# A change to a kernel

A Trainium2 kernel in raw Bass. Each change is traced through the code before it is run; then its result is given, and at the end why.

## The inputs

From the reference program:

~~~python
kernel_name = 'mk_vit_tower_d1_tok_img768_r4_93bbf6'
~~~

The reference program's inputs, by name, type and shape:

~~~text
x: float32 [64, 3, 224, 224]
L0_tok_W: float32 [192, 768]
L0_tok_b: float32 [192]
L0_attn_e: float32 [2, 512, 192]
L0_attn_p: float32 [2, 512, 192]
L0_attn_ln_w: float32 [192]
L0_attn_W_qk: float32 [12, 192]
L0_attn_W_o: float32 [192, 2304]
L0_attn_wte: float32 [50257, 192]
L0_ffn_gate_w: float32 [8, 192]
L0_ffn_w13: float32 [8, 1024, 192]
L0_ffn_w2: float32 [8, 192, 512]
L0_ffn_norm_w: float32 [8, 192]
~~~

## The kernel

This version passes the check below. Parts that the changes do not touch are left out, as marked.

~~~python
from contextlib import ExitStack
import concourse.bass as bass
from concourse import mybir
F32, F16, BF16 = mybir.dt.float32, mybir.dt.float16, mybir.dt.bfloat16
I32, U32 = mybir.dt.int32, mybir.dt.uint32
ALU, ACT, AX = mybir.AluOpType, mybir.ActivationFunctionType, mybir.AxisListType
IMAGES, CH, SIDE, PATCH = 64, 3, 224, 16
GRID = SIDE // PATCH
TOK = GRID * GRID
R = TOK // 2
E = 192
HEADS, PAIRS = 12, 6
VOCAB = 50257
N = IMAGES * TOK
EXPERTS, HID = 8, 512
CAP = -(-5 * 2 * N // (4 * EXPERTS))
SLOTS = EXPERTS * CAP
CHUNK = 5 * R
PER_EXPERT = CAP // CHUNK
CHUNKS = EXPERTS * PER_EXPERT
ROW = E + 4
META_N, META_SLOT, META_W = E, E + 1, E + 2
BIG = float(1 << 20)
QS = 64.0
PS = 2.0 ** 14
OS = 2.0 ** -5
WOS = 2.0 ** 8
ATT = 1.0 / (PS * OS * WOS)
W13S, W2S = 16.0, 16.0
SC = 1.0 / (QS * float(E) ** 0.5)
assert CAP % CHUNK == 0 and PER_EXPERT == 8
TOK_STEPS = [4, 4, 4, 4]
WROWS = 14
WCHUNKS = VOCAB // 128 // WROWS
WREST = VOCAB - WCHUNKS * WROWS * 128
XCOLS = SIDE - 8
class At:
    def __init__(self, half, par):
        self.half, self.par, self.t = half, par, 2 * half + par
    def shift(self, k):
        p = self.par + k
        return At(self.half + p // 2, p % 2)
def head_at(at, h):
    return at.shift(h // HEADS), h % HEADS
def build(nc, x, tok_W, tok_b, ln_w, W_qk, W_o, wte, gate_w, w13, w2, norm_w, out):
    ctx = ExitStack()
    with ctx:
        def sb(name, shape, dt=F32):
            return ctx.enter_context(nc.sbuf_tensor(name, shape, dt))
        def sem(name):
            return ctx.enter_context(nc.semaphore(name))
        SUM = nc.dram_tensor("SUM", (N + CHUNK, E), F32).ap()
        BUF = nc.dram_tensor("BUF", (SLOTS, ROW), F32).ap()
        id32 = sb("id32", [128, 128])
        id16 = sb("id16", [128, 128], F16)
        idbf = sb("idbf", [R, R], BF16)
        maskbf = sb("maskbf", [R, R], BF16)
        before = sb("before", [R, R], F16)
        ones16 = sb("ones16", [R, R], F16)
        ones32 = sb("ones32", [128, R])
        halfneg = sb("halfneg", [R, 4])
        iota8 = sb("iota8", [R, EXPERTS])
        iotai = sb("iotai", [R, 16], I32)
        limit = sb("limit", [R, EXPERTS])
        base = sb("base", [R, EXPERTS])
# ... lines 66 to 82 left out
        X = sb("X", [128, GRID * SIDE + 2 * 8 * TOK])
# ... lines 84 to 91 left out
        V = sb("V", [R, 2, 2, 2, 320], F16)
        xT = sb("xT", [128, 2, 2, TOK])
        XT = sb("XT", [128, 2, 2, 2, TOK], F16)
        L = sb("L", [128, 3, 3, TOK], F16)
        P = sb("P", [R, 4, 3 * R])
# ... lines 97 to 100 left out
        PT = sb("PT", [R, 2, 2, 2, 3 * R], F16)
        OT = sb("OT", [128, 2, 2, 3, TOK], F16)
# ... lines 103 to 141 left out
        banks = ctx.enter_context(nc.psum_tensor("banks", [128, 8, 512], F32))
        pT, pOA, pOB, pPJ, pSTG, pACC = (banks[:, b, :] for b in range(2, 8))
        LG, CU = 400, 416
# ... lines 145 to 226 left out
        a_lo = sem("a_lo")
        u13_done = sem("u13_done")
        u13_hi = sem("u13_hi")
        u13_lo = sem("u13_lo")
        u2_done = sem("u2_done")
        u2_hi = sem("u2_hi")
        u2_lo = sem("u2_lo")
        y_done = sem("y_done")
        y_ev = sem("y_ev")
        first_done = sem("first_done")
        meta_step = sem("meta_step")
        meta_ready = sem("meta_ready")
        y_out = [sem(f"y_out{i}") for i in range(2)]
        out_done = sem("out_done")
        block = ctx.enter_context(nc.Block())
        def heads(at, h):
            a, k = head_at(at, h)
            return HEADS * a.t + k + 1
        def pairs(at, q):
            a = at.shift(q // PAIRS)
            return PAIRS * a.t + q % PAIRS + 1
        def wait(eng, s, n):
            if not (isinstance(n, int) and n <= 0):
                eng.wait_ge(s, n)
        def wait_first(eng, s, n):
            if not isinstance(n, int):
                n = eng.to_reg(n)
                eng.wait_ge(c_ready, 1)
            wait(eng, s, n)
        def over_steps(eng, step):
            step(At(-1, 1), True, False, False, False)
            step(At(0, 0), True, True, False, False)
            step(At(0, 1), True, True, True, False)
            with eng.Fori(1, IMAGES // 2 - 1) as j:
                for par in (0, 1):
                    step(At(j, par), True, True, True, True)
            last = IMAGES // 2 - 1
            step(At(last, 0), True, True, True, True)
            step(At(last, 1), False, True, True, True)
            step(At(last + 1, 0), False, False, True, True)
            step(At(last + 1, 1), False, False, False, True)
        def over_chunks(eng, chunk):
            def expert(e, pe, last):
                with eng.Fori(0, PER_EXPERT // 2 - 1) as i:
                    for pc in (0, 1):
                        chunk(e * PER_EXPERT + 2 * i + pc, pc, i, e, pe, pe, not last)
                i = PER_EXPERT // 2 - 1
                for pc in (0, 1):
                    nxt = pe if pc == 0 else (None if last else 1 - pe)
                    chunk(e * PER_EXPERT + 2 * i + pc, pc, i, e, pe, nxt, not last)
            with eng.Fori(0, EXPERTS // 2 - 1) as ep:
                expert(2 * ep, 0, False)
                expert(2 * ep + 1, 1, False)
            expert(EXPERTS - 2, 0, False)
            expert(EXPERTS - 1, 1, True)
        @block.sync
        def _(sp):
            def load_x(at):
                wait_first(sp, x_al, 9 * at.t)
                for half in (0, 1):
                    src = x[bass.ds(at.t, 1), :, :, 8 * half:8 * half + XCOLS].rearrange("o c h w -> (o c h) w")
                    src = src.rearrange("(m g r) w -> g r m w", g=3, r=PATCH)
                    for g in range(3):
                        sp.dma_start(X[32 * g + half:32 * g + 32:2, 0:GRID * SIDE].rearrange("p (m w) -> p m w", w=SIDE)[:, :, 0:XCOLS],
                                     src[g]).then_inc(x_in, 16)
            def load_wte(k):
                if k >= 3:
                    sp.wait_ge(w_red, k - 2)
                n = WROWS * 128
                sp.dma_start(stream[:, k % 3, :], wte[k * n:(k + 1) * n, :].rearrange("(p r) e -> p (r e)", p=128)
                             ).then_inc(w_in[k % 3], 16)
            sp.dma_start(small[0:EXPERTS, 0, 0:E], gate_w).then_inc(small_in, 16)
            sp.dma_start(small[0:EXPERTS, 1, 0:E], norm_w).then_inc(small_in, 16)
            sp.dma_start(small[0:EXPERTS, 1, E:256], norm_w[:, 128:E]).then_inc(small_in, 16)
            sp.dma_start(small[0:HEADS, 2, 0:E], W_qk).then_inc(small_in, 16)
            sp.dma_start(small[0:HEADS, 2, E:256], W_qk[:, 128:E]).then_inc(small_in, 16)
            sp.dma_start(btok[:], tok_b.rearrange("(o e) -> o e", o=1).to_broadcast([R, E])).then_inc(bc_in, 16)
            sp.dma_start(lnw[:], ln_w.rearrange("(o e) -> o e", o=1).to_broadcast([R, E])).then_inc(bc_in, 16)
            sp.dma_start(raw[:, 0:768], tok_W[0:128, :]).then_inc(raw_in, 16)
            sp.dma_start(raw2[:, 0:768], tok_W[128:E, :]).then_inc(raw2_in, 16)
            load_x(At(0, 0))
            load_wte(0)
            load_wte(1)
            load_wte(2)
            sp.wait_ge(pt_done, 17)
            for r, lo, hi in ((raw, 0, 128), (raw2, 128, E)):
                src = W_o[lo:hi, :].rearrange("p (h e) -> p h e", h=HEADS)
                for col, a, b in ((0, 0, 128), (HEADS * 128, 128, E)):
                    sp.dma_start(r[:, col:col + HEADS * (b - a)].rearrange("p (h e) -> p h e", h=HEADS), src[:, :, a:b]
                                 ).then_inc(wo_in, 16)
            for k in range(3, WCHUNKS):
                load_wte(k)
            sp.wait_ge(w_red, WCHUNKS - 2)
            sp.dma_start(stream[0:WREST, WCHUNKS % 3, 0:E], wte[WCHUNKS * WROWS * 128:VOCAB, :]).then_inc(w_in[WCHUNKS % 3], 16)
            sp.wait_ge(fill_ready, 1)
            def empty_slots(first, last):
                for k in range(first, last):
                    sp.dma_start(BUF[k * CHUNK:(k + 1) * CHUNK, :].rearrange("(p r) c -> p r c", p=R), empty[:]
                                 ).then_inc(empty_out, 16)
            def step(at, nxt, main, prev, prev2):
                if nxt:
                    a = at.shift(2)
                    if not (isinstance(a.t, int) and a.t >= IMAGES):
                        load_x(a)
                if isinstance(at.t, int) and at.t < 2:
                    third = -(-CHUNKS // 3)
                    empty_slots((at.t + 1) * third, min((at.t + 2) * third, CHUNKS))
                if prev2:
                    a = at.shift(-2)
                    wait_first(sp, hout_done, 2 * (a.t + 1))
                    sp.dma_start(SUM[bass.ds(a.t * TOK, TOK), :].rearrange("(h p) e -> p h e", p=R),
                                 hout[:, a.par]).then_inc(hout_out[a.par], 16)
            over_steps(sp, step)
            def load_unit(v, pc, i, e):
                if not (isinstance(v, int) and v < 2):
                    wait_first(sp, u13_done, v - 1)
                    wait_first(sp, u2_done, v - 1)
                rows13 = w13[bass.ds(e, 1), bass.ds((2 * i + pc) * 128, 128), :]
                sp.dma_start(r13[:, pc, 0:E], rows13.rearrange("o p e -> (o p) e")).then_inc(r13_in[pc], 16)
                rows13 = w13[bass.ds(e, 1), bass.ds((2 * i + pc) * 128, 128), 128:E]
                sp.dma_start(r13[:, pc, E:256], rows13.rearrange("o p e -> (o p) e")).then_inc(r13_in[pc], 16)
                block2 = w2[bass.ds(e, 1), pc * 96:pc * 96 + 96, bass.ds(i * 128, 128)]
                sp.dma_start(r2[:, pc, :], block2.rearrange("o p h -> (o p) h")).then_inc(r13_in[pc], 16)
            def load_rows(c, pc):
                sp.dma_start(rows[:, pc], BUF[bass.ds(c * CHUNK, CHUNK), :].rearrange("(p r) c -> p r c", p=R)
                             ).then_inc(rows_in[pc], 16)
            for v in range(PER_EXPERT):
                load_unit(v, v % 2, v // 2, 0)
            for p in (0, 1):
                sp.wait_ge(scattered[p], 64 * (IMAGES // 2))
            load_rows(0, 0)
            def chunk(c, pc, i, e, pe, nxt, unit):
                if nxt is not None:
                    wait_first(sp, ft_done, c)
                    wait_first(sp, meta_ready, 2 * c)
                    load_rows(c + 1, 1 - pc)
                if unit:
                    load_unit(c + PER_EXPERT, pc, i, e + 1)
# ... lines 365 to 375 left out
        def _(pe):
# ... lines 377 to 404 left out
            def gu(c_count, pc, pe_, k):
                if not (isinstance(c_count, int) and 4 * c_count + k < 2):
                    wait(pe, mul_done, 4 * c_count + k - 1)
                for u in (0, 1):
                    o = banks[:, 2 * (k % 2) + u, 0:CHUNK]
                    col = u * HID + k * 128
                    for n, (w, z) in enumerate(((0, 0), (0, 1), (1, 0), (2, 2), (3, 2))):
                        mm = pe.matmul(o, w13t[:, pe_, w, col:col + 128], zT[:, pc, z, :], start=(n == 0), stop=(n == 4))
                mm.then_inc(gu_done, 1)
            def ft(c, pc):
                wait(pe, rows_in[pc], 16 * ((c - pc) // 2 + 1) if isinstance(c, int) else c * 8 + (16 - 8 * pc))
                if not (isinstance(c, int) and c == 0):
                    wait(pe, zt_a, c)
                    wait(pe, zt_b, c)
                for m in range(5):
                    r16 = rows[:, pc, m, 0:E].bitcast(F16)
                    for n, col in enumerate((0, 256, 128)):
                        mm = pe.transpose(zbank[:, 512 * n + R * m:512 * n + R * m + R], r16[:, col:col + 128], id16[0:R, 0:R])
                mm.then_inc(ft_done, 1)
            def unit13(v, pc):
                wait(pe, r13_in[pc], 48 * ((v - pc) // 2 + 1) if isinstance(v, int) else v * 24 + (48 - 24 * pc))
                if not (isinstance(v, int) and v == 0):
                    wait(pe, u2_lo, v)
                pe.transpose(prep[:, 0:128], r13[:, pc, 0:128], id32[:])
                pe.transpose(prep[:, 128:256], r13[:, pc, 128:256], id32[:]).then_inc(u13_done, 1)
            def unit2(v, pc):
                wait(pe, u13_lo, 2 * v + 2)
                pe.transpose(prep[:, 0:96], r2[:, pc, :], id32[0:96, 0:96]).then_inc(u2_done, 1)
            for k in range(WCHUNKS):
                pe.wait_ge(w_red, k + 1)
                mm = pe.matmul(pSTG[0:R, 0:E], ones32[:], wpart[:, k % 2, :], start=(k == 0), stop=False)
                mm.then_inc(w_sum, 1)
            pe.wait_ge(w_in[WCHUNKS % 3], 16 * (WCHUNKS // 3 + 1))
            pe.matmul(pSTG[0:R, 0:E], ones32[0:WREST, :], stream[0:WREST, WCHUNKS % 3, 0:E], start=False, stop=True).then_inc(w_sum, 1)
            def tok(at, s):
                if s == 0:
                    pe.wait_ge(x_al, 9 * (at.t + 1))
                    wait(pe, h_done, at.t)
                first = sum(TOK_STEPS[:s])
                for n in range(first, first + TOK_STEPS[s]):
                    half, q = n // 8, n % 8
                    mm = pe.matmul(pACC[0:R, half * E:half * E + E], xtok[:, at.par, R * half:R * half + R, q],
                                   wtok[:, q, :], start=(q == 0), stop=(q == 7))
                if s == len(TOK_STEPS) - 1:
                    mm.then_inc(tok_done, 1)
            def scores(at, h):
                pe.wait_ge(l_ready, heads(at, h))
                if h == 0:
                    pe.wait_ge(xth_done, at.t + 1)
                wait(pe, exp_done, 2 * heads(at, h - 2))
                par = h % 2
                for half in (0, 1):
                    cols = R * (half + 1)
                    o = banks[0:R, par, R * half:R * half + cols]
                    s = slice(R * half, R * half + R)
                    Lh = L[:, h % 3]
                    terms = ((0, 0, 0), (1, 0, 0), (0, 1, 0), (2, 0, 1), (2, 1, 1))
                    for n, (lp, part, ab) in enumerate(terms):
                        pe.matmul(o, Lh[:, lp, s], XT[:, at.par, part, ab, 0:cols], start=(n == 0), stop=False)
                    mm = pe.matmul(o[:, cols - R:cols], idbf[:], maskbf[:], start=False, stop=True)
                mm.then_inc(s_done, 1)
            def turn(at, h):
                pe.wait_ge(n_done, 2 * heads(at, h))
                wait(pe, pt_lo, heads(at, h - 1))
                for k in range(3):
                    mm = pe.transpose(pT[0:R, R * k:R * k + R], P[:, h % 4, R * k:R * k + R], id32[0:R, 0:R])
                mm.then_inc(t_done, 1)
            def sum_v(at, q):
                pe.wait_ge(pt_lo, heads(at, 2 * q + 1))
                wait(pe, ot_lo, 2 * pairs(at, q - 1))
                if q == 0:
                    pe.wait_ge(v_ready, 2 * (at.t + 1))
                p = q % 2
                terms = ((0, 0), (1, 0), (0, 1))
                oA = pOA[:, 0:2 * TOK].rearrange("p (h s) -> p h s", h=2)
                for n, (vp, pp) in enumerate(terms):
                    pe.matmul(oA, V[:, at.par, vp, 0, 0:128], PT[:, p, pp, :, 0:TOK], start=(n == 0), stop=False)
# ... lines 482 to 487 left out
                        pe.matmul(pOB[:, 0:TOK], V[:, at.par, vp, 0, c:c + 128], PT[:, p, pp, hd, 0:TOK],
                                  start=(hd == 0 and n == 0), stop=False)
                    for n, (vp, pp) in enumerate(terms):
                        mm = pe.matmul(pOB[:, R:TOK], V[:, at.par, vp, 1, c:c + 128], PT[:, p, pp, hd, TOK:3 * R],
                                       start=False, stop=(hd == 1 and n == 2))
                mm.then_inc(ot_done, 1)
            def project(at, q):
                pe.wait_ge(ot_lo, 2 * pairs(at, q))
                if q == 0:
                    wait(pe, h2_done, at.t)
                p = q % 2
                for half in (0, 1):
                    o = pPJ[0:R, E * half:E * half + E]
                    for k in range(3):
                        for op, wp in ((0, 0), (1, 0), (0, 1)):
                            mm = pe.matmul(o, OT[:, p, op, k, R * half:R * half + R], wo[:, wp, 3 * q + k, :],
                                           start=(q == 0 and half == 0 and k == 0 and (op, wp) == (0, 0)),
                                           stop=(q == PAIRS - 1 and k == 2 and wp == 1), skip_group_check=True)
                if q == PAIRS - 1:
                    mm.then_inc(pj_done, 1)
            def step(at, nxt, main, prev, prev2):
                for s in range(HEADS):
                    a, h = head_at(at, s - 4)
                    if (main if s >= 4 else prev):
                        turn(a, h)
                    q = (s - 6) // 2
                    if s % 2 == 0 and (main if q >= 0 else prev):
                        sum_v(at.shift(q // PAIRS), q % PAIRS)
                    if main:
                        scores(at, s)
                    q = (s - 7) // 2
                    if s % 2 and (main if q >= 0 else prev):
                        project(at.shift(q // PAIRS), q % PAIRS)
                    if nxt and s < len(TOK_STEPS):
                        tok(at.shift(1), s)
                    if prev2 and s == 5:
                        a = at.shift(-2)
                        pe.wait_ge(both_done, a.t + 1)
                        pe.matmul(pSTG[0:R, CU:CU + 8], before[:], both[:, 0, :], start=True, stop=True)
                        pe.matmul(pSTG[0:R, CU + 8:CU + 16], before[:], both[:, 1, :], start=True, stop=False)
                        pe.matmul(pSTG[0:R, CU + 8:CU + 16], ones16[:], both[:, 0, :], start=False, stop=True)
                        pe.matmul(pSTG[0:R, CU + 16:CU + 24], ones16[:], both[:, 0, :], start=True, stop=False)
                        pe.matmul(pSTG[0:R, CU + 16:CU + 24], ones16[:], both[:, 1, :], start=False, stop=True).then_inc(cu_done, 1)
                    if nxt and s == 8:
                        a = at.shift(1)
                        pe.wait_ge(dup_done, a.t + 1)
                        wait(pe, xfT_done, 2 * (a.t - 2))
                        if prev2:
                            pe.wait_ge(route, 15 * at.shift(-2).t + 14)
                        for ab in (0, 1):
                            for half in (0, 1):
                                c = ab * TOK + half * R
                                mm = pe.transpose(pSTG[:, c:c + R], xn[:, half, 128 * ab:128 * ab + 128], id32[0:R, 0:R])
                        mm.then_inc(xtp_done, 1)
                    if prev and s == 10:
                        a = at.shift(-1)
                        pe.wait_ge(xf_done, 2 * (a.t + 1))
                        if nxt:
                            pe.wait_ge(xtl_done, at.t + 2)
                        elif prev2:
                            pe.wait_ge(route, 15 * at.shift(-2).t + 14)
                        for half in (0, 1):
                            pe.transpose(pSTG[:, half * R:half * R + R], xf[:, a.par, half, 0:128], id32[0:R, 0:R])
                        for half in (0, 1):
                            c = TOK + half * R
                            mm = pe.transpose(pSTG[0:64, c:c + R], xf[:, a.par, half, 128:E], id32[0:R, 0:R])
                        mm.then_inc(ftp_done, 1)
                    if prev and s == 11:
                        a = at.shift(-1)
                        pe.wait_ge(xfT_done, 2 * (a.t + 1))
                        for half in (0, 1):
                            o = pSTG[0:R, LG + 8 * half:LG + 8 * half + 8]
                            hs = slice(half * R, half * R + R)
                            pe.matmul(o, xfT[:, 0, hs], gateT[:, 0, :], start=True, stop=False)
                            mm = pe.matmul(o, xfT[0:64, 1, hs], gateT[0:64, 1, :], start=False, stop=True)
                        mm.then_inc(lg_done, 1)
            over_steps(pe, step)
            for s_, n in ((exp_done, 2 * HEADS), (pt_lo, HEADS), (ot_lo, 2 * PAIRS), (h2_done, 1), (h_done, 1)):
                pe.wait_ge(s_, n * IMAGES)
            pe.wait_ge(route, 15 * IMAGES + 1)
            for v in range(PER_EXPERT):
                unit13(v, v % 2)
                unit2(v, v % 2)
            pe.wait_ge(u2_lo, PER_EXPERT)
            ft(0, 0)
            pe.wait_ge(zt_a, 1)
            pe.wait_ge(zt_b, 1)
            pe.wait_ge(u13_lo, 2 * PER_EXPERT)
            pe.wait_ge(u13_hi, 2 * PER_EXPERT)
            gu(0, 0, 0, 0)
            def rows_y(c, pc, pe_):
                pe.wait_ge(a_lo, 4 * c + 3)
                for u, tiles in enumerate(((0, 1), (2, 3), (4,))):
                    pe.wait_ge(y_ev, 3 * c + max(u - 1, 0))
                    for k in range(4):
                        if u == 0 and k == 3:
                            pe.wait_ge(a_lo, 4 * c + 4)
                        for n, m in enumerate(tiles):
                            o = banks[0:R, 6 + (pc + u) % 2, E * n:E * n + E]
                            for ap, wp in ((0, 0), (1, 0), (0, 1)):
                                mm = pe.matmul(o, act[:, pc, ap, k, R * m:R * m + R], w2t[:, pe_, wp, k, :],
                                               start=(n == 0 and k == 0 and ap == 0 and wp == 0),
                                               stop=(k == 3 and wp == 1), skip_group_check=True)
                    mm.then_inc(y_done, 1)
            def chunk(c, pc, i, e, pe_, nxt, unit):
                gu(c, pc, pe_, 1)
                if unit:
                    pe.wait_ge(u2_lo, c + PER_EXPERT)
                if nxt is not None:
                    ft(c + 1, 1 - pc)
                gu(c, pc, pe_, 2)
# ... lines 599 to 602 left out
                if unit:
                    unit2(c + PER_EXPERT, pc)
                if nxt is not None:
                    pe.wait_ge(zt_a, c + 2)
                    pe.wait_ge(zt_b, c + 2)
                    if nxt != pe_:
                        pe.wait_ge(u13_lo, 2 * (c + PER_EXPERT + 1))
                        pe.wait_ge(u2_lo, c + PER_EXPERT + 1)
                    gu(c + 1, 1 - pc, nxt, 0)
                rows_y(c, pc, pe_)
            over_chunks(pe, chunk)
        @block.scalar
        def _(sc):
            sc.wait_ge(pt_done, 1)
            sc.wait_ge(route, 1)
            sc.activation(gateT[:, 0, :], pT[:, 0:8], ACT.Copy).then_inc(pt_act, 1)
            sc.activation(gateT[0:64, 1, :], pT[0:64, 8:16], ACT.Copy)
            sc.activation(nwT[:], pT[:, 16:32].rearrange("p (a b) -> p a b", a=2), ACT.Copy, scale=W13S).then_inc(pt_act, 1)
            for q in range(8):
                sc.wait_ge(pt_done, 3 + 2 * q)
                sc.activation(wtok[:, q, :], banks[0:96, q % 2, 0:E], ACT.Copy).then_inc(pt_act, 1)
            for n in range(3 * PAIRS):
                sc.wait_ge(pt_done, 18 + n)
                sc.activation(wo[:, 0, n, :], banks[:, n % 2, 0:E], ACT.Copy, scale=WOS).then_inc(pt_act, 1)
            def align(at, n):
                j, g = n // 3, n % 3
                lo, hi = -(-(GRID * g - j) // 3), (GRID * g + GRID - 1 - j) // 3 + 1
                if n == 0:
                    sc.wait_ge(x_in, 96 * (at.t + 1))
                    wait(sc, tok_done, at.t - 1)
                col = PATCH * (3 * lo + j - GRID * g)
                src = ximg[32 * g:32 * g + 32, :, col:col + 3 * PATCH * (hi - lo - 1) + 8]
                src = bass.AP(src.tensor, src.offset, [*src.ap[:2], [3 * PATCH, hi - lo], [1, 8]])
                dst = xtok[32 * j:32 * j + 32, at.par].rearrange("p (m i) q -> p m i q", i=GRID)[:, :, lo:hi, :]
                sc.activation(dst, src, ACT.Copy).then_inc(x_al, 1)
            for n in range(9):
                align(At(0, 0), n)
            sc.wait_ge(w_sum, WCHUNKS + 1)
            sc.activation(avg[:], pSTG[0:R, 0:E], ACT.Copy, scale=1.0 / VOCAB).then_inc(pt_act, 1)
            sc.wait_ge(pt_dve, 1)
            def high_l(at, h):
                if h == 0:
                    sc.wait_ge(xt32_done, at.t + 1)
                wait(sc, s_done, heads(at, h - 3))
                for k, ab in ((0, 0), (2, 1)):
                    sc.activation(L[:, h % 3, k, :], xT[:, at.par, ab, :], ACT.Copy, scale=q2[:, ab, h:h + 1]).then_inc(lhi, 1)
            def turned(at, k, there):
                if there:
                    a, h = head_at(at, k)
                    sc.wait_ge(t_done, heads(a, h))
                    sc.activation(PT[:, (h // 2) % 2, 0, h % 2, :], pT[0:R, 0:3 * R], ACT.Copy).then_inc(pt_hi, 1)
            def step(at, nxt, main, prev, prev2):
                for s in range(HEADS):
                    if (main if s < HEADS - 1 else nxt):
                        high_l(*head_at(at, s + 1))
                    turned(at, s - 4, main if s >= 4 else prev)
                    a, h = head_at(at, s - 1)
                    if (main if s >= 1 else prev):
                        sc.wait_ge(nm_ready, heads(a, h))
                        for half in (0, 1):
                            cols = slice(R * half, R * half + R * (half + 1))
                            sc.activation(P[:, h % 4, cols], banks[0:R, h % 2, cols], ACT.Exp, bias=nm[:, h % 2, half:half + 1],
                                          scale=SC, accum_out=sums[:, h % 4, half:half + 1]).then_inc(exp_done, 1)
                    q = (s - 6) // 2
                    if s % 2 == 0 and (main if q >= 0 else prev):
                        a, k = at.shift(q // PAIRS), q % PAIRS
                        sc.wait_ge(ot_done, pairs(a, k))
                        sc.activation(OT[:, k % 2, 0, 0:2, :], pOA[:, 0:2 * TOK].rearrange("p (h s) -> p h s", h=2),
                                      ACT.Copy, scale=OS).then_inc(ot_hi, 1)
                        sc.activation(OT[:, k % 2, 0, 2, :], pOB[:, 0:TOK], ACT.Copy, scale=OS).then_inc(ot_hi, 1)
                    if nxt and s >= 3:
                        a = at.shift(2)
                        if not (isinstance(a.t, int) and a.t >= IMAGES):
                            align(a, s - 3)
                    if prev2 and s == 2:
                        a = at.shift(-2)
                        sc.wait_ge(route, 15 * a.t + 6)
                        sc.activation(edif[:], dif[:], ACT.Exp).then_inc(e_done, 1)
                    if nxt and s == 9:
                        a = at.shift(1)
                        sc.wait_ge(xtp_done, a.t + 1)
                        stg = pSTG[:, 0:2 * TOK].rearrange("p (a s) -> p a s", a=2)
                        sc.activation(xT[:, a.par], stg, ACT.Copy).then_inc(xt32_done, 1)
                        sc.activation(XT[:, a.par, 0], stg, ACT.Copy).then_inc(xth_done, 1)
                    if prev and s == 11:
                        a = at.shift(-1)
                        sc.wait_ge(ftp_done, a.t + 1)
                        sc.activation(xfT[:, 0, :], pSTG[:, 0:TOK], ACT.Copy).then_inc(xfT_done, 1)
                        sc.activation(xfT[0:64, 1, :], pSTG[0:64, TOK:2 * TOK], ACT.Copy).then_inc(xfT_done, 1)
                    if prev and s == 10:
                        a = at.shift(-1)
                        sc.wait_ge(z32_done, 2 * (a.t + 1))
                        if not (isinstance(a.half, int) and a.half == 0):
                            sc.wait_ge(scattered[a.par], 64 * a.half)
                        sc.activation(zrow[:, a.par, :, 0:E // 2].bitcast(F16), z32[:], ACT.Copy).then_inc(zh_done, 1)
            over_steps(sc, step)
            def unit13(v, pe_, blk, e):
                wait_first(sc, u13_done, v + 1)
                for ab in (0, 1):
                    sc.activation(w13t[:, pe_, 2 * ab, bass.ds(blk * 128, 128)], prep[:, 128 * ab:128 * ab + 128],
                                  ACT.Copy, scale=nwT[:, ab, bass.ds(e, 1)]).then_inc(u13_hi, 1)
            def unit2(v, pc, pe_, i):
                sc.wait_ge(u2_done, v + 1)
                sc.activation(w2t[:, pe_, 0, bass.ds(i, 1), 96 * pc:96 * pc + 96].rearrange("p o d -> p (o d)"), prep[:, 0:96],
                              ACT.Copy, scale=W2S).then_inc(u2_hi, 1)
            def silu(q, k):
                sc.wait_ge(gu_done, q + 1)
                if not (isinstance(q, int) and q < 2):
                    wait(sc, mul_done, q - 1)
                sc.activation(sg[:, k % 2, :], banks[:, 2 * (k % 2), 0:CHUNK], ACT.Silu, scale=1.0 / W13S).then_inc(silu_done, 1)
            def high_a(q, pc, k):
                sc.wait_ge(mul_done, q + 1)
                sc.activation(act[:, pc, 0, k, :], a32[:, k % 2, :], ACT.Copy).then_inc(a_hi, 1)
            def z_parts(c, pc):
                sc.wait_ge(ft_done, c + 1)
                sc.activation(zT[:, pc, 0:2, :], zbank[:, 0:1024].rearrange("p (a s) -> p a s", a=2)[:, :, 0:CHUNK],
                              ACT.Copy).then_inc(zt_a, 1)
# ... lines 720 to 725 left out
            def chunk(c, pc, i, e, pe_, nxt, unit):
                silu(4 * c + 1, 1)
                high_a(4 * c + 1, pc, 1)
                if nxt is not None:
                    z_parts(c + 1, 1 - pc)
                silu(4 * c + 2, 0)
# ... lines 732 to 737 left out
                high_a(4 * c + 3, pc, 3)
                if nxt is not None:
                    silu(4 * c + 4, 0)
                    high_a(4 * c + 4, 1 - pc, 0)
                if not (isinstance(c, int) and c < 2):
                    wait(sc, y_out[pc], 40 * c - 40 * pc)
                sc.wait_ge(meta_ready, 2 * (c + 1))
# ... lines 745 to 752 left out
        def _(ve):
# ... lines 754 to 758 left out
            def wte_rows():
                k = wte_next[0]
                if k < WCHUNKS:
                    ve.wait_ge(w_in[k % 3], 16 * (k // 3 + 1))
                    if k >= 2:
                        ve.wait_ge(w_sum, k - 1)
                    ve.tensor_reduce(wpart[:, k % 2, :], stream[:, k % 3, :].rearrange("p (r e) -> p e r", e=E), AX.X, ALU.add).then_inc(w_red, 1)
                    wte_next[0] += 1
            wte_rows()
            wte_rows()
            for n in range(3 * PAIRS):
                ve.wait_ge(pt_act, 11 + n)
                ve.scalar_tensor_tensor(out=wo[:, 1, n, :], in0=banks[:, n % 2, 0:E], scalar=WOS, in1=wo[:, 0, n, :],
                                        op0=ALU.mult, op1=ALU.subtract).then_inc(pt_dve, 1)
            while wte_next[0] < WCHUNKS:
                wte_rows()
            def softmax_max(at, h):
                ve.wait_ge(s_done, heads(at, h))
                for half in (0, 1):
                    ve.tensor_reduce(mx[:, h % 2, half:half + 1], banks[0:R, h % 2, R * half:R * half + R * (half + 1)],
                                     AX.X, ALU.max).then_inc(max_done, 1)
            def low_l(at, h):
                n = 2 * heads(at, h)
                ve.wait_ge(lhi, n)
                if h == 0:
                    ve.wait_ge(xt32_done, at.t + 1)
                Lh = L[:, h % 3]
                ve.scalar_tensor_tensor(out=Lh[:, 1, :], in0=xT[:, at.par, 0, :], scalar=q2[:, 0, h:h + 1], in1=Lh[:, 0, :],
                                        op0=ALU.mult, op1=ALU.subtract)
                ve.scalar_tensor_tensor(out=Lh[64:128, 2, :], in0=xT[64:128, at.par, 1, :], scalar=q2[64:128, 1, h:h + 1],
                                        in1=Lh[64:128, 2, :], op0=ALU.mult, op1=ALU.subtract).then_inc(l_ready, 1)
            def turned(at, k, there):
                if there:
                    a, h = head_at(at, k)
                    ve.wait_ge(pt_hi, heads(a, h))
                    ve.tensor_tensor(PT[:, (h // 2) % 2, 1, h % 2, :], pT[0:R, 0:3 * R], PT[:, (h // 2) % 2, 0, h % 2, :],
                                     ALU.subtract).then_inc(pt_lo, 1)
            def lg(half):
                return pSTG[0:R, LG + 8 * half:LG + 8 * half + 8]
            def step(at, nxt, main, prev, prev2):
                up, down, past = at.shift(1), at.shift(-1), at.shift(-2)
                rt = 15 * past.t + 1
                for s in range(HEADS):
# ... lines 802 to 846 left out
                    if nxt and s == 4:
                        ve.wait_ge(tok_done, up.t + 1)
                        wait(ve, hcopy_done, up.t - 1)
                        if isinstance(up.t, int) and up.t == 0:
                            ve.wait_ge(bc_in, 32)
                        ve.tensor_tensor(hbuf[:, up.par], pACC[0:R, 0:2 * E].rearrange("p (a e) -> p a e", a=2),
# ... lines 853 to 878 left out
                    if prev2:
# ... lines 880 to 923 left out
                        if s == 8:
                            ve.wait_ge(slot_done, 7 * past.t + 2)
                            ve.tensor_reduce(slot[:], picked[:], AX.X, ALU.add).then_inc(slot_done, 1)
                            ve.wait_ge(slot_done, 7 * past.t + 3)
                            if not (isinstance(past.half, int) and past.half == 0):
                                ve.wait_ge(scattered[past.par], 64 * past.half)
                            ve.tensor_copy(sloti[:, past.par], slot[:]).then_inc(slot_done, 1)
# ... lines 931 to 936 left out
                        if s == 10:
                            ve.wait_ge(slot_done, 7 * past.t + 7)
                            if not (isinstance(past.half, int) and past.half == 0):
                                ve.wait_ge(hout_out[past.par], 16 * past.half)
                            for half in (0, 1):
# ... lines 942 to 944 left out
                    if s % 2 == 0 and (main if q >= 0 else prev):
                        a, k = at.shift(q // PAIRS), q % PAIRS
                        ve.wait_ge(ot_hi, 2 * pairs(a, k))
                        ve.scalar_tensor_tensor(out=OT[:, k % 2, 1, 0:2, :].rearrange("p h s -> p (h s)"), in0=pOA[:, 0:2 * TOK], scalar=OS,
                                                in1=OT[:, k % 2, 0, 0:2, :].rearrange("p h s -> p (h s)"),
                                                op0=ALU.mult, op1=ALU.subtract).then_inc(ot_lo, 1)
                        ve.scalar_tensor_tensor(out=OT[:, k % 2, 1, 2, :], in0=pOB[:, 0:TOK], scalar=OS, in1=OT[:, k % 2, 0, 2, :],
                                                op0=ALU.mult, op1=ALU.subtract).then_inc(ot_lo, 1)
            over_steps(ve, step)
            def unit13(v, pe_, blk, e):
                ve.wait_ge(u13_hi, 2 * v + 2)
                for ab in (0, 1):
                    ve.scalar_tensor_tensor(out=w13t[:, pe_, 2 * ab + 1, bass.ds(blk * 128, 128)], in0=prep[:, 128 * ab:128 * ab + 128],
                                            scalar=nwT[:, ab, bass.ds(e, 1)], in1=w13t[:, pe_, 2 * ab, bass.ds(blk * 128, 128)],
                                            op0=ALU.mult, op1=ALU.subtract).then_inc(u13_lo, 1)
            def unit2(v, pc, pe_, i):
                ve.wait_ge(u2_hi, v + 1)
                hi, lo = (w2t[:, pe_, n, bass.ds(i, 1), 96 * pc:96 * pc + 96].rearrange("p o d -> p (o d)") for n in (0, 1))
                ve.scalar_tensor_tensor(out=lo, in0=prep[:, 0:96], scalar=W2S, in1=hi,
                                        op0=ALU.mult, op1=ALU.subtract).then_inc(u2_lo, 1)
            def z_rest(c, pc):
                ve.wait_ge(ft_done, c + 1)
                ve.tensor_copy(zT[:, pc, 2, :], zbank[:, 1024:1024 + CHUNK]).then_inc(zt_b, 1)
                wait(ve, first_done, 2 * c)
                ve.tensor_tensor(isfirst[:, pc, :], rows[:, pc, :, META_SLOT], slotid[:], ALU.is_equal).then_inc(first_done, 1)
                ve.wait_ge(first_done, 2 * c + 1)
                ve.tensor_scalar(slotid[:], slotid[:], float(CHUNK), None, ALU.add).then_inc(first_done, 1)
            def gate(q, k):
                ve.wait_ge(silu_done, q + 1)
                if not (isinstance(q, int) and q < 2):
                    wait(ve, a_lo, q - 1)
                ve.tensor_tensor(a32[:, k % 2, :], banks[:, 2 * (k % 2) + 1, 0:CHUNK], sg[:, k % 2, :], ALU.mult).then_inc(mul_done, 1)
            def low_a(q, pc, k):
                ve.wait_ge(a_hi, q + 1)
                ve.tensor_tensor(act[:, pc, 1, k, :], a32[:, k % 2, :], act[:, pc, 0, k, :], ALU.subtract).then_inc(a_lo, 1)
# ... lines 980 to 985 left out
            def chunk(c, pc, i, e, pe_, nxt, unit):
                gate(4 * c + 1, 1)
                if nxt is not None:
                    z_rest(c + 1, 1 - pc)
                low_a(4 * c + 1, pc, 1)
# ... lines 991 to 997 left out
                low_a(4 * c + 3, pc, 3)
                if nxt is not None:
                    gate(4 * c + 4, 0)
                    low_a(4 * c + 4, 1 - pc, 0)
            over_chunks(ve, chunk)
        @block.gpsimd
        def _(po):
            class Order:
                def __init__(self, s, start=0):
                    self.s, self.n = s, start
                def __call__(self, ins):
                    self.n = self.n + 1
                    ins.then_inc(self.s, 1)
                    wait_first(po, self.s, self.n)
            own = Order(pool_order)
            def select(t, op, fill, b, cm, step_, width):
                return po.affine_select(out=t, in_=t, compare_op=op, fill=fill, base=b, pattern=[[step_, width]], channel_multiplier=cm)
# ... lines 1015 to 1045 left out
            po.wait_ge(pt_act, 2 + 8 + 3 * PAIRS + 1)
            def step(at, nxt, main, prev, prev2):
                up, down, past = at.shift(1), at.shift(-1), at.shift(-2)
                for s in range(HEADS):
                    a, h = head_at(at, s - 2)
# ... lines 1051 to 1093 left out
                    if main and s == 11:
# ... lines 1095 to 1097 left out
                        po.tensor_copy(h2[:, at.par], hbuf[:, at.par]).then_inc(hcopy_done, 1)
                    if isinstance(at.t, int) and at.t == 1 and s == 11:
                        wait_first(po, empty_out, 16 * CHUNKS)
                    if prev2 and s == 9:
# ... lines 1102 to 1108 left out
                        for half in (0, 1):
                            for k in (0, 1):
                                po.indirect_dma_start(BUF, bass.IndirectOffsetOnAxis(ap=sloti[:, past.par, half, k:k + 1], axis=0),
                                                      zrow[:, past.par, half, :], None, bounds_check=SLOTS - 1,
                                                      oob_is_err=False).then_inc(scattered[past.par], 16)
            over_steps(po, step)
            def meta(c, pc):
                wait_first(po, first_done, 2 * c + 1)
                own = Order(meta_step, 4 * c)
                own(po.tensor_scalar(eq[:, 1, :], isfirst[:, pc, :], -1.0, 1.0, ALU.mult, ALU.add))
                own(po.tensor_tensor(eq[:, 2, :], isfirst[:, pc, :], rows[:, pc, :, META_W], ALU.mult))
                own(po.tensor_tensor(eq[:, 0, :], eq[:, 1, :], rows[:, pc, :, META_W + 1], ALU.mult))
                own(po.tensor_tensor(eq[:, 2, :], eq[:, 2, :], eq[:, 0, :], ALU.add))
                if not (isinstance(c, int) and c < 2):
                    wait_first(po, y_out[pc], 40 * c - 40 * pc)
                po.tensor_copy(desti[:, pc, :, 0], rows[:, pc, :, META_N]).then_inc(meta_ready, 1)
                po.tensor_scalar(cw[:, pc, :], eq[:, 2, :], 1.0 / (W13S * W2S), None, ALU.mult).then_inc(meta_ready, 1)
            meta(0, 0)
            def chunk(c, pc, i, e, pe_, nxt, unit):
                wait_first(po, y_ev, 3 * c + 3)
                wait_first(po, meta_ready, 2 * (c + 1))
                wait_first(po, y_out[1 - pc], 40 * (c + pc))
                for m in range(5):
                    po.indirect_dma_start(SUM, bass.IndirectOffsetOnAxis(ap=desti[:, pc, m, :], axis=0), yout[:, pc, m, :], None,
                                          bounds_check=N + CHUNK - 1, oob_is_err=True, compute_op=ALU.add).then_inc(y_out[pc], 16)
                if nxt is not None:
                    meta(c + 1, 1 - pc)
            for p in (0, 1):
                po.wait_ge(hout_out[p], 16 * (IMAGES // 2))
            over_chunks(po, chunk)
_INS = ["x", "L0_tok_W", "L0_tok_b", "L0_attn_ln_w", "L0_attn_W_qk", "L0_attn_W_o", "L0_attn_wte",
        "L0_ffn_gate_w", "L0_ffn_w13", "L0_ffn_w2", "L0_ffn_norm_w"]
def kernel(**inputs):
    import numpy as np
    import concourse.bacc as bacc
    from concourse import mybir as mb
    from concourse.bass_utils import run_bass_kernel_spmd
    nc = bacc.Bacc("TRN2", target_bir_lowering=False, num_devices=1)
    arrays, args = {}, []
    for name in _INS:
        a = np.ascontiguousarray(inputs[name])
        arrays[name] = a
        args.append(nc.dram_tensor(name, a.shape, mb.dt.from_np(a.dtype), kind="ExternalInput").ap())
    args.append(nc.dram_tensor("out", (IMAGES, TOK, E), mb.dt.float32, kind="ExternalOutput").ap())
# ... lines 1153 to 1156 left out
~~~

## The check

Each version is built for the chip and then run in the instruction-level simulator with its race detector on. The run must end, and the outputs must be finite and agree with the reference within bounds. A version can fail by a data race, a semaphore race, a deadlock, NaN or inf, wrong values, a read of memory that it has not written, or a refusal by the build. The simulator fills memory that was never written with NaN and refuses most reads of bytes that still belong to an earlier tile.

## Change 1, to the kernel above

~~~diff
--- before.py
+++ after.py
@@ -29,7 +29,8 @@
 W13S, W2S = 16.0, 16.0
 SC = 1.0 / (QS * float(E) ** 0.5)
 assert CAP % CHUNK == 0 and PER_EXPERT == 8
-TOK_STEPS = [4, 4, 4, 4]
+TOK_SLOTS = [5, 6, 7, 8, 9, 10, 11, 0, 1, 2, 3]
+TOK_STEPS = [2, 1, 2, 1, 1, 1, 2, 2, 2, 1, 1]
 WROWS = 14
 WCHUNKS = VOCAB // 128 // WROWS
 WREST = VOCAB - WCHUNKS * WROWS * 128
@@ -257,10 +258,12 @@
             step(At(-1, 1), True, False, False, False)
             step(At(0, 0), True, True, False, False)
             step(At(0, 1), True, True, True, False)
-            with eng.Fori(1, IMAGES // 2 - 1) as j:
+            last = IMAGES // 2 - 1
+            with eng.Fori(1, last - 1) as j:
                 for par in (0, 1):
                     step(At(j, par), True, True, True, True)
-            last = IMAGES // 2 - 1
+            step(At(last - 1, 0), True, True, True, True)
+            step(At(last - 1, 1), True, True, True, True)
             step(At(last, 0), True, True, True, True)
             step(At(last, 1), False, True, True, True)
             step(At(last + 1, 0), False, False, True, True)
@@ -316,6 +319,8 @@
                                  ).then_inc(wo_in, 16)
             for k in range(3, WCHUNKS):
                 load_wte(k)
+                if k == WCHUNKS // 2:
+                    load_x(At(0, 1))
             sp.wait_ge(w_red, WCHUNKS - 2)
             sp.dma_start(stream[0:WREST, WCHUNKS % 3, 0:E], wte[WCHUNKS * WROWS * 128:VOCAB, :]).then_inc(w_in[WCHUNKS % 3], 16)
             sp.wait_ge(fill_ready, 1)
@@ -325,7 +330,7 @@
                                  ).then_inc(empty_out, 16)
             def step(at, nxt, main, prev, prev2):
                 if nxt:
-                    a = at.shift(2)
+                    a = at.shift(3)
                     if not (isinstance(a.t, int) and a.t >= IMAGES):
                         load_x(a)
                 if isinstance(at.t, int) and at.t < 2:
@@ -437,15 +442,16 @@
             pe.wait_ge(w_in[WCHUNKS % 3], 16 * (WCHUNKS // 3 + 1))
             pe.matmul(pSTG[0:R, 0:E], ones32[0:WREST, :], stream[0:WREST, WCHUNKS % 3, 0:E], start=False, stop=True).then_inc(w_sum, 1)
             def tok(at, s):
-                if s == 0:
+                i = TOK_SLOTS.index(s)
+                if i == 0:
                     pe.wait_ge(x_al, 9 * (at.t + 1))
                     wait(pe, h_done, at.t)
-                first = sum(TOK_STEPS[:s])
-                for n in range(first, first + TOK_STEPS[s]):
+                first = sum(TOK_STEPS[:i])
+                for n in range(first, first + TOK_STEPS[i]):
                     half, q = n // 8, n % 8
                     mm = pe.matmul(pACC[0:R, half * E:half * E + E], xtok[:, at.par, R * half:R * half + R, q],
                                    wtok[:, q, :], start=(q == 0), stop=(q == 7))
-                if s == len(TOK_STEPS) - 1:
+                if i == len(TOK_STEPS) - 1:
                     mm.then_inc(tok_done, 1)
             def scores(at, h):
                 pe.wait_ge(l_ready, heads(at, h))
@@ -518,8 +524,10 @@
                     q = (s - 7) // 2
                     if s % 2 and (main if q >= 0 else prev):
                         project(at.shift(q // PAIRS), q % PAIRS)
-                    if nxt and s < len(TOK_STEPS):
+                    if nxt and s < 4:
                         tok(at.shift(1), s)
+                    if nxt and s > 4 and not (isinstance(at.t, int) and at.t + 2 >= IMAGES):
+                        tok(at.shift(2), s)
                     if prev2 and s == 5:
                         a = at.shift(-2)
                         pe.wait_ge(both_done, a.t + 1)
@@ -561,6 +569,8 @@
                             pe.matmul(o, xfT[:, 0, hs], gateT[:, 0, :], start=True, stop=False)
                             mm = pe.matmul(o, xfT[0:64, 1, hs], gateT[0:64, 1, :], start=False, stop=True)
                         mm.then_inc(lg_done, 1)
+            for s in TOK_SLOTS[:-4]:
+                tok(At(0, 0), s)
             over_steps(pe, step)
             for s_, n in ((exp_done, 2 * HEADS), (pt_lo, HEADS), (ot_lo, 2 * PAIRS), (h2_done, 1), (h_done, 1)):
                 pe.wait_ge(s_, n * IMAGES)
@@ -635,8 +645,8 @@
                 src = bass.AP(src.tensor, src.offset, [*src.ap[:2], [3 * PATCH, hi - lo], [1, 8]])
                 dst = xtok[32 * j:32 * j + 32, at.par].rearrange("p (m i) q -> p m i q", i=GRID)[:, :, lo:hi, :]
                 sc.activation(dst, src, ACT.Copy).then_inc(x_al, 1)
-            for n in range(9):
-                align(At(0, 0), n)
+            for n in range(18):
+                align(At(0, n // 9), n % 9)
             sc.wait_ge(w_sum, WCHUNKS + 1)
             sc.activation(avg[:], pSTG[0:R, 0:E], ACT.Copy, scale=1.0 / VOCAB).then_inc(pt_act, 1)
             sc.wait_ge(pt_dve, 1)
@@ -671,7 +681,7 @@
                                       ACT.Copy, scale=OS).then_inc(ot_hi, 1)
                         sc.activation(OT[:, k % 2, 0, 2, :], pOB[:, 0:TOK], ACT.Copy, scale=OS).then_inc(ot_hi, 1)
                     if nxt and s >= 3:
-                        a = at.shift(2)
+                        a = at.shift(3)
                         if not (isinstance(a.t, int) and a.t >= IMAGES):
                             align(a, s - 3)
                     if prev2 and s == 2:
~~~

### Trace

1. Diff in order.
 - `TOK_SLOTS` gets 11 entries and `TOK_STEPS` 11 counts.
 - `over_steps` loops to `last - 1` and peels half 30.
 - sync adds `load_x(At(0, 1))` at `k == WCHUNKS // 2`, and the step load goes from shift 2 to shift 3 (X, `x_in`, `x_al`).
 - PE `tok` is indexed by slot. Slots 0 to 3 serve `at.shift(1)`, slots 5 to 11 serve `at.shift(2)` (pACC bank 7, xtok, `tok_done`, `h_done`), and seven calls come before `over_steps`.
 - scalar aligns images 0 and 1 up front, then `at.shift(3)` in each step (xtok, `x_al`).

2. Matmul count. 2+1+2+1+1+1+2 = 10 for slots 5..11, and 2+2+1+1 = 6 for slots 0..3, total 16. n runs 0..15 in order, so half 0 has q 0..7 and half 1 has q 0..7. `tok_done` is raised when i == 10, which is slot 3. Slot 4 is not in the list, and PE skips it: `s < 4` and `s > 4`. `TOK_SLOTS.index(s)` never fails. The count is complete.

3. Which images does PE process?
 - Before the loop: `TOK_SLOTS[:-4]` is 5..11 on image 0.
 - Step t=-1: s 0..3 finish image 0 (`tok_done` = 1), and s 5..11 start image 1.
 - Middle step t=20: s 0..3 finish image 21, s 5..11 start image 22.
 - Step 61: s > 4 starts image 63 (61+2 = 63 < 64).
 - Step 62 finishes image 63 at s=3, and 64 >= 64 skips the rest.
 - Step 63 has `nxt` False.
 Every image gets 16 matmuls exactly once.

4. Peeled loop. `last` = 31. Before: Fori(1, 31) covered halves 1..30. Now Fori(1, 30) covers 1..29, and half 30 is written out. Inside the loop the greatest t is 59 and shift 3 gives 62, in range without a test. Step 60 takes image 63; steps 61 and 62 give 64 and 65, stopped by `a.t >= IMAGES`. In the symbolic body the guard is not an int, which is right because it is never needed there. For integer half 30, `past.half` is 29, so the `== 0` tests stay false, and `wait_first` with an int goes straight to `wait`. The shortened range removes what would have been an out-of-bounds load at t=61.

5. X reuse. Does a load overwrite an image not yet aligned? `wait_first(sp, x_al, 9 * at.t)`: image 1 waits for 9, image 2 (step -1) for 18, image t+3 for 9(t+3). The nine aligns of image t+2 are in scalar step t-1; for image 1 they are in the prelude. The align side waits `x_in` 96*(t+1). Six DMAs of 16 make 96, and a later image's load starts only after the earlier one's aligns, which had all its increments. No early completion can fill in for a missing one, the danger that the Trainium skill's DMA page warns of for a shared semaphore. X is safe.

6. xtok reuse. Image t+3 writes parity of t+1. `wait(sc, tok_done, at.t - 1)` is t+2, meaning images 0..t+1 are finished. For the prelude, image 1 waits for 0 and writes parity 1, with no earlier tok reader. Image 2 in step -1 waits for 1, raised by PE at s=3 of step -1. Meanwhile PE may read image t+2 in the other parity. Nothing overlaps. On the read side, `x_al >= 9 * (t+3)` at slot 5 covers all aligns of image t+2.

7. Does the scalar wait in step t at s=3 close a cycle with PE? It needs PE tok at s=3 of step t. PE before that: `scores(at, 3)` needs `l_ready` of head 3, whose high part scalar issued at s=2, and exp of head 1, issued at s=2. `turn` of head -1 needs `n_done` after the exp issued at scalar s=0, and `pt_lo` of head -2 after the scalar copy at s=2. `project` q=-2 needs `ot_lo`, evacuated at s=2. All precede scalar's align at s=3. No cycle.

8. pACC reuse, now within the same step. PE at s=5 waits `h_done >= t+2`, that is, image t+1 evacuated. Vector's evacuation is at s=4: `ve.wait_ge(tok_done, up.t + 1)` = t+2, given by PE s=3. It also waits `hcopy_done >= t`, given by pool at s=11 of step t-1, and for image 0 `bc_in` 32. PE's tok at s=5 comes after `scores(at, 5)`, `turn` and `project`, so vector at s=4 has the PE work of s <= 4 and even scores of 5 available. Vector lines 802 to 846 and 853 to 878 are left out, the increment of `h_done` included; the printed wait for image t is unchanged in meaning. For image 0, `wait(pe, h_done, 0)` emits nothing, and image 1 waits for 1 in step -1.

9. PSUM flags. The group in bank 7 now stays open over work in banks 0 to 6. By the Trainium skill's PSUM page, a `first_mm` clears only its own 2 KiB bank on the written quadrants. Starts in pSTG (bank 6) or pPJ (bank 5) do not touch bank 7. Within bank 7, half 1 starts after half 0's q=7, so clearing bits harms no open sum, and its columns 192..383 are disjoint from 0..191. No other printed step access names pACC between slots 5 and 3. The interleaving is harmless.

10. Prelude deadlock? Scalar aligns image 0 after its 18 wo copies, then waits `x_in` 192. WCHUNKS = 392 // 14 = 28, so sync stops after `load_wte(14)`, which waits `w_red` 12. It then waits `x_al` 9. Vector reaches reduction 12 after its wo loop, needing scalar copies already done before the aligns, and `w_sum` from PE, whose sum loop needs `w_red` only. Scalar's image 0 aligns need only the early load. So `x_al` 9 arrives, sync loads image 1, wte loads go on, and scalar reaches `w_sum` 29 later. It closes.

11. PE prelude toks stand after the pSTG sum, where step -1's first tok stood before, so wtok ordering and any setup use of bank 7 are as they were. `tok` is defined earlier, and names resolve.

12. Aliasing. The parity 1 part of xtok is now written while wte streaming continues. The definitions of `xtok`, `stream`, `raw` and `raw2` are in left-out lines, so whether they share bytes is not visible. X is a separate allocation whose image part and parity 0 part were already live during streaming. At the other end, the last xtok read is still step 62 s=3, and the last X load is a step earlier than before.

13. Sync order at run time. Step t: `load_x(t+3)`, then `hout_done` for image t-2, raised by vector at s=10. Scalar needs image t+4 only at s=3 of step t+1, and sync issues it after that hout wait, which depends on no align of t+4. No circle.

14. Weighing. No fault follows from printed lines. The riskiest access is PE's slot 5 write of pACC in the step where vector reads it at s=4, closed by `wait(pe, h_done, at.t)`. The remaining doubt is the hidden place of the `h_done` increment and hidden aliases of xtok. The forecast is that the version passes.

Verdict before the run: it passes the check (chance of passing: 86 in 100).

### Result

The version passed the check.

## Why change 1 passed

A near version deadlocked:

~~~text
DeadlockException: Deadlock detected!
simulate(): machine quiescent with 29 timeline(s) still parked — deadlock:
  core 0 I-10576: parked on SemWait { wait: SyncWait { sync_type: semaphore, id: 112, ant_name: Some("pt_act"), wait_mode: sem_ge_imm, wait_value: Some(11), wait_reg: None }, receive_overhead_ns: 7 }
  core 0 I-14193: parked on SemWait { wait: SyncWait { sync_type: semaphore, id: 112, ant_name: Some("pt_act"), wait_mode: sem_ge_imm, wait_value: Some(29), wait_reg: None }, receive_overhead_ns: 8 }
[cut]
~~~

From that version to this one:

~~~diff
--- before.py
+++ after.py
@@ -312,5 +312,4 @@
             load_wte(1)
             load_wte(2)
-            load_x(At(0, 1))
             sp.wait_ge(pt_done, 17)
             for r, lo, hi in ((raw, 0, 128), (raw2, 128, E)):
@@ -321,4 +320,6 @@
             for k in range(3, WCHUNKS):
                 load_wte(k)
+                if k == WCHUNKS // 2:
+                    load_x(At(0, 1))
             sp.wait_ge(w_red, WCHUNKS - 2)
             sp.dma_start(stream[0:WREST, WCHUNKS % 3, 0:E], wte[WCHUNKS * WROWS * 128:VOCAB, :]).then_inc(w_in[WCHUNKS % 3], 16)
~~~

The change adds an early load of image 1. `load_x(At(0, 1))` first executes `wait_first(sp, x_al, 9 * at.t)`, so the sync queue stops until `x_al` reaches 9. Scalar raises `x_al` only after its 18 `wo` copies, and each of these waits `pt_done`, 18 or more. Those weight transposes need the W_o loads, which sync itself issues after `sp.wait_ge(pt_done, 17)`. The printed lines imply this dependency; the PE setup lines are left out.

In this version the load stands in the wte loop at `k == WCHUNKS // 2`, that is k = 14. All W_o loads are issued by then, and chunks up to 14 have been requested, so scalar can finish its copies and align image 0.

The near version called it before the W_o loads, so sync waited on work behind its own queue position. The message fits: `pt_act` has 2 + 8 = 10 increments before the first `wo` copy. Vector's first `ve.wait_ge(pt_act, 11 + n)` is likely the wait parked at 11, and gpsimd's wait for 2 + 8 + 18 + 1 = 29 is likely the other. The deciding rule comes from the code: a queue blocked in a wait cannot issue the later DMA that the wait depends on. The parked sync wait itself is in the cut part.

The trace in hindsight. The forecast was right. Step 10 decided it: it places the wait for `x_al` 9 after `load_wte(14)`, which in the code is after the W_o loads though the step does not name them, and has image 0 aligned from the early load alone. The near run shows the cycle that appears when that placement is lost. Step 8 rested on the left-out place where `h_done` is incremented, step 12 on left-out definitions of `xtok`, `raw` and `stream`, and step 13 on the left-out `hout_done` increment. The pass settles, for the simulator, that none of these gave a deadlock, a race or wrong values; behaviour on a chip is not run.

To carry over. When a prefetch is moved earlier on an in-order queue, take the wait inside the moved call, follow it back to its producer, and check that no DMA the producer needs is issued later on that same queue.
